# A change to a kernel

A Trainium2 kernel in Tile. Each change is traced through the code before it is run; then its result is given, and at the end why.

## The inputs

The reference program's inputs, by name, type and shape:

~~~text
x: float32 [4, 1024, 256]
ctx_1024: float32 [4, 77, 256]
_lenS2: int32 [4]
L0_attn_ln_w: float32 [256]
L0_attn_ln_b: float32 [256]
L0_attn_Wq: float32 [256, 256]
L0_attn_Wk: float32 [256, 256]
L0_attn_Wv: float32 [256, 512]
L0_attn_conv_q: float32 [256, 4]
L0_attn_conv_k: float32 [256, 4]
L0_attn_conv_v: float32 [512, 4]
L0_attn_Wb: float32 [256, 4]
L0_attn_Wa: float32 [256, 4]
L0_attn_A_log: float32 [4]
L0_attn_dt_bias: float32 [4]
L0_attn_Wg: float32 [256, 512]
L0_attn_norm_w: float32 [128]
L0_attn_Wo: float32 [512, 256]
L0_xattn_Wq: float32 [256, 1024]
L0_xattn_Wk: float32 [256, 1024]
L0_xattn_Wv: float32 [256, 1024]
L0_xattn_Wo: float32 [1024, 256]
L0_xattn_q_norm_w: float32 [64]
L0_xattn_k_norm_w: float32 [64]
L0_ffn_router_w: float32 [8, 256]
L0_ffn_gate_w: float32 [8, 256, 512]
L0_ffn_gate_b: float32 [8, 512]
L0_ffn_up_w: float32 [8, 256, 512]
L0_ffn_up_b: float32 [8, 512]
L0_ffn_down_w: float32 [8, 512, 256]
L0_ffn_down_b: float32 [8, 256]
~~~

## The kernel

This version passes the check below.

~~~python
from contextlib import ExitStack
import numpy as np
import concourse.bass as bass
import concourse.tile as tile
from concourse import mybir
from concourse._compat import with_exitstack
F32 = mybir.dt.float32
I32 = mybir.dt.int32
AF = mybir.ActivationFunctionType
ALU = mybir.AluOpType
AX = mybir.AxisListType
PSUM = bass.MemoryType.PSUM
P = 128
B, T, D = 4, 1024, 256
NS = T // P
KC = D // P
H, HK, HV = 4, 64, 128
DV = H * HV
NCH = (2 * D + DV) // P
NQK = 2 * D // P
KCONV = 4
HALO = KCONV - 1
XH, XD, SC = 16, 64, 77
XC = XH * XD // P
NE, FF = 8, 512
FC = FF // P
EPS = 1e-5
LEVELS = (2, 4, 8, 16, 32, 64)
C_LNW, C_LNB = 0, KC
C_CONV = 2 * KC
C_XQ = C_CONV + NCH * KCONV
C_XK = C_XQ + 1
C_GB = C_XK + 1
C_UB = C_GB + NE * FC
NCOLS = C_UB + NE * FC
R_ALOG, R_DT, R_NW = 0, H, 2 * H
NROWS = 2 * H + HV
K_ID, K_LE, K_GT, K_NGE, K_ONE, K_M1, K_M1T = range(7)
K_LEV = 7
NSQ = K_LEV + len(LEVELS)
N_POS, N_PART, N_HEAD = 0, SC, SC + 1
N_LT = N_HEAD + 2
NNARROW = N_LT + NE * NE
def _consts():
    k = np.arange(P)[:, None]
    c = np.arange(P)[None, :]
    def level(m):
        return (k // m == c // m + 1) & ((c // m) % 2 == 0)
    sq = np.zeros((NSQ, P, P), np.float32)
    sq[K_ID] = k == c
    sq[K_LE] = k <= c
    sq[K_GT] = k > c
    sq[K_NGE] = -1.0 * (c >= k)
    sq[K_ONE] = 1.0
    sq[K_M1] = level(1)
    sq[K_M1T] = level(1).T
    for n, m in enumerate(LEVELS):
        sq[K_LEV + n] = level(m)
    narrow = np.zeros((P, NNARROW), np.float32)
    narrow[:, N_POS : N_POS + SC] = np.arange(SC)
    narrow[:, N_PART] = np.arange(P)
    narrow[:, N_HEAD : N_HEAD + 2] = k // XD == np.arange(2)
    e = np.arange(NE)
    narrow[:, N_LT:] = (e[None, :] < e[:, None]).reshape(-1)
    return np.ascontiguousarray(sq.transpose(1, 0, 2)), narrow
@with_exitstack
def kernel_body(ctx: ExitStack, tc: tile.TileContext, a: dict, out: bass.AP, upto=3):
    nc = tc.nc
    mm = nc.tensor.matmul
    def bc(ap, shape):
        return ap.to_broadcast(shape)
    const = ctx.enter_context(tc.tile_pool(name="const", bufs=1))
    keep = ctx.enter_context(tc.tile_pool(name="keep", bufs=1))
    ps_pool = ctx.enter_context(tc.tile_pool(name="ps", bufs=8, space=PSUM))
    def bank(name):
        return ps_pool.tile([P, 512], F32, tag="bank", name=name)
    sq = const.tile([P, NSQ, P], F32, name="sq")
    nc.sync.dma_start(out=sq, in_=a["consts"])
    nw = const.tile([P, NNARROW], F32, name="nw")
    nc.sync.dma_start(out=nw, in_=a["narrow"])
    cols = const.tile([P, NCOLS], F32, name="cols")
    nc.sync.dma_start(out=cols, in_=a["cols"])
    rows = const.tile([P, NROWS], F32, name="rows")
    nc.sync.dma_start(out=rows, in_=a["rows"])
    ident, le, gt, nge, ones = (sq[:, n, :] for n in (K_ID, K_LE, K_GT, K_NGE, K_ONE))
    nhalf = const.tile([P, 64], F32, name="nhalf")
    nc.gpsimd.memset(nhalf, -0.5)
    xs = []
    for i in range(NS):
        xt = keep.tile([P, B, D], F32, tag=f"xs{i}", name=f"xs{i}")
        nc.sync.dma_start(out=xt, in_=a["x"][:, i * P : (i + 1) * P, :].rearrange("b p d -> p b d"))
        xs.append(xt)
    def rsqrt(pool, src, n, eps, scale, name):
        r = pool.tile([P, n], F32, tag=name, name=name, bufs=4)
        nc.vector.tensor_scalar(r, src, scale, eps, ALU.mult, ALU.add)
        nc.gpsimd.tensor_tensor(r, r, nhalf[:, :n], ALU.pow)
        return r
    def moments(pool, src, name):
        st = pool.tile([P, 6], F32, tag=f"st{name}", name=f"st{name}", bufs=4)
        mv = pool.tile([P, 2], F32, tag=f"mv{name}", name=f"mv{name}", bufs=4)
        nc.vector.bn_stats(st, src)
        nc.vector.bn_aggr(mv, st)
        return mv
    def layernorm(pool, dst, src, name):
        mv = moments(pool, src, name)
        r = rsqrt(pool, mv[:, 1:2], 1, EPS, 1.0, f"rs{name}")
        nc.vector.tensor_scalar(dst, src, mv[:, 0:1], r, ALU.subtract, ALU.mult)
    def dump():
        for i in range(NS):
            nc.sync.dma_start(
                out=out[:, i * P : (i + 1) * P, :].rearrange("b p d -> p b d"), in_=xs[i]
            )
    def interleave(*gens):
        gens = list(gens)
        while gens:
            for g in list(gens):
                if next(g, gens) is gens:
                    gens.remove(g)
    scan_scope, proj_scope = ExitStack(), ExitStack()
    wp = scan_scope.enter_context(tc.tile_pool(name="dw", bufs=1))
    wk = scan_scope.enter_context(tc.tile_pool(name="dwk", bufs=2))
    slab = scan_scope.enter_context(tc.tile_pool(name="dslab", bufs=2))
    pj = proj_scope.enter_context(tc.tile_pool(name="pj", bufs=1, side="right"))
    wqkv = pj.tile([P, KC, NCH * P], F32, name="wqkv")
    wba = pj.tile([P, KC, 2 * H], F32, name="wba")
    off = 0
    for name, n in (("L0_attn_Wq", D), ("L0_attn_Wk", D), ("L0_attn_Wv", DV)):
        nc.scalar.dma_start(
            out=wqkv[:, :, off : off + n], in_=a[name].rearrange("(c p) n -> p c n", p=P)
        )
        off += n
    nc.scalar.dma_start(out=wba, in_=a["wba"].rearrange("(c p) n -> p c n", p=P))
    wg = wp.tile([P, KC, DV], F32, name="wg")
    nc.scalar.dma_start(out=wg, in_=a["L0_attn_Wg"].rearrange("(c p) n -> p c n", p=P))
    wo = wp.tile([P, H, D], F32, name="wo")
    nc.scalar.dma_start(out=wo, in_=a["L0_attn_Wo"].rearrange("(h p) n -> p h n", p=P))
    nega = pj.tile([P, H], F32, name="nega")
    nc.scalar.activation(nega, rows[:, R_ALOG : R_ALOG + H], AF.Exp)
    nc.vector.tensor_scalar(nega, nega, 1e30, -1.0, ALU.min, ALU.mult)
    state = []
    for b in range(B):
        s = wp.tile([P, 2, 2 * HV], F32, tag=f"state{b}", name=f"state{b}")
        nc.gpsimd.memset(s, 0.0)
        state.append(s)
    halo = pj.tile([P, NCH, B, HALO], F32, name="halo")
    nc.gpsimd.memset(halo, 0.0)
    def project(i, made):
        nT = slab.tile([P, KC, B * P], F32, tag="nT", name="nT")
        nrm = []
        for b in range(B):
            n = pj.tile([P, D], F32, tag="nrm", name="nrm", bufs=4)
            layernorm(slab, n, xs[i][:, b, :], "a")
            nrm.append(n)
        for c in range(KC):
            pt = bank("pt")
            for b in range(B):
                nc.tensor.transpose(
                    pt[:, b * P : (b + 1) * P], nrm[b][:, c * P : (c + 1) * P], ident
                )
            yield
            nc.vector.tensor_scalar(
                nT[:, c, :],
                pt,
                cols[:, C_LNW + c : C_LNW + c + 1],
                cols[:, C_LNB + c : C_LNB + c + 1],
                ALU.mult,
                ALU.add,
            )
        pb = bank("pb")
        pba = pb[:, 0 : B * 2 * H].rearrange("p (b n) -> p b n", b=B)
        for b in range(B):
            for kc in range(KC):
                mm(
                    pba[:, b, :],
                    lhsT=nT[:, kc, b * P : (b + 1) * P],
                    rhs=wba[:, kc, :],
                    start=kc == 0,
                    stop=kc == KC - 1,
                )
        yield
        def small(name):
            return slab.tile([P, B, H], F32, tag=name, name=name)
        beta, za, u, s, s2, p, g = (small(n) for n in ("beta", "za", "u", "s", "s2", "p", "g"))
        nc.scalar.activation(beta, pba[:, :, 0:H], AF.Exp, scale=-1.0)
        nc.vector.tensor_tensor(
            za,
            pba[:, :, H : 2 * H],
            bc(rows[:, R_DT : R_DT + H].unsqueeze(1), [P, B, H]),
            ALU.add,
        )
        nc.vector.tensor_scalar_add(beta, beta, 1.0)
        nc.vector.reciprocal(beta, beta)
        nc.vector.scalar_tensor_tensor(u, za, -1.0, za, ALU.mult, ALU.max)
        nc.scalar.activation(u, u, AF.Exp, scale=-1.0)
        nc.vector.tensor_scalar_add(s, u, 2.0)
        nc.vector.reciprocal(s, s)
        nc.vector.tensor_tensor(s, s, u, ALU.mult)
        nc.vector.tensor_tensor(s2, s, s, ALU.mult)
        nc.vector.tensor_scalar_mul(p, s2, 1.0 / 17)
        for k in (15, 13, 11, 9, 7, 5, 3):
            nc.vector.scalar_tensor_tensor(p, p, 1.0 / k, s2, ALU.add, ALU.mult)
        nc.vector.scalar_tensor_tensor(p, p, 1.0, s, ALU.add, ALU.mult)
        nc.vector.tensor_scalar_max(za, za, 0.0)
        nc.vector.scalar_tensor_tensor(g, p, 2.0, za, ALU.mult, ALU.add)
        nc.vector.tensor_tensor(g, g, bc(nega.unsqueeze(1), [P, B, H]), ALU.mult)
        nc.vector.tensor_scalar_max(g, g, -1e30)
        pd = bank("pd")
        for n, m in enumerate((le, gt, ones)):
            mm(
                pd[:, n * B * H : (n + 1) * B * H],
                lhsT=m,
                rhs=g.rearrange("p b h -> p (b h)"),
                start=True,
                stop=True,
            )
        yield
        ex = slab.tile([P, 3, B, H], F32, tag="ex", name="ex")
        nc.scalar.activation(ex.rearrange("p n b h -> p (n b h)"), pd[:, 0 : 3 * B * H], AF.Exp)
        nb, cw, cd = (small(n) for n in ("nb", "cw", "cd"))
        nc.vector.tensor_scalar_mul(nb, beta, -1.0)
        nc.vector.tensor_scalar_mul(cw, ex[:, 0], -1.0)
        nc.vector.tensor_tensor(cd, ex[:, 1], beta, ALU.mult)
        el = slab.tile([P, B, 2], F32, tag="el", name="el")
        whole = ex[:, 2].rearrange("p b (r q) -> p b r q", q=2)
        for par in range(2):
            h0 = par * HK
            nc.vector.tensor_copy(el[h0 : h0 + HK], whole[h0 : h0 + HK, :, :, par])
        chans = []
        for c in range(NCH):
            pp = bank("pp")
            for kc in range(KC):
                mm(
                    pp,
                    lhsT=wqkv[:, kc, c * P : (c + 1) * P],
                    rhs=nT[:, kc, :],
                    start=kc == 0,
                    stop=kc == KC - 1,
                )
            yield
            pre = pj.tile([P, B, HALO + P], F32, tag="pre", name="pre", bufs=3)
            nc.gpsimd.tensor_copy(pre[:, :, 0:HALO], halo[:, c])
            nc.scalar.copy(pre[:, :, HALO:], pp.rearrange("p (b t) -> p b t", b=B))
            nc.gpsimd.tensor_copy(halo[:, c], pre[:, :, P : P + HALO])
            acc = pj.tile([P, B, P], F32, tag="acc", name="acc", bufs=2)
            w0 = C_CONV + c * KCONV
            nc.vector.tensor_scalar_mul(acc, pre[:, :, 0:P], cols[:, w0 : w0 + 1])
            for j in range(1, KCONV):
                nc.vector.scalar_tensor_tensor(
                    acc, pre[:, :, j : j + P], cols[:, w0 + j : w0 + j + 1], acc, ALU.mult, ALU.add
                )
            ch = pj.tile([P, B, P], F32, tag=f"ch{c}", name="ch")
            nc.scalar.activation(ch, acc, AF.Silu)
            chans.append(ch)
        made.update(nT=nT, chans=chans, g=g, ex=ex, nb=nb, cw=cw, cd=cd, el=el)
    def work(name, shape, **kw):
        return wk.tile(shape, F32, tag=name, name=name, **kw)
    def scale(dst, src, by, n):
        nc.gpsimd.tensor_tensor(dst, src, bc(by.unsqueeze(2), [P, H, n]), ALU.mult)
    def prepare(b, made, t):
        g, ex, chans = made["g"], made["ex"], made["chans"]
        pt = bank("ptok")
        for c in range(NQK):
            nc.tensor.transpose(pt[:, c * P : (c + 1) * P], chans[c][:, b, :], ident)
        gm = work("gm", [P, H, P], bufs=1)
        nc.gpsimd.tensor_tensor(
            gm, bc(le.unsqueeze(1), [P, H, P]), bc(g[:, b, :].unsqueeze(2), [P, H, P]), ALU.mult
        )
        yield
        pt3 = pt.rearrange("p (h d) -> p h d", d=HK)
        sqr = work("sqr", [P, 2 * H, HK])
        nc.scalar.activation(sqr, pt3, AF.Square)
        ss = slab.tile([P, 2 * H], F32, tag="ss", name="ss", bufs=4)
        nc.vector.tensor_reduce(ss, sqr, AX.X, ALU.add)
        rr = rsqrt(slab, ss, 2 * H, 1e-6, 1.0, "rr")
        nc.gpsimd.tensor_scalar_mul(rr[:, 0:H], rr[:, 0:H], HK**-0.5)
        pe = bank("pe")
        mm(pe, lhsT=gt, rhs=gm.rearrange("p h t -> p (h t)"), start=True, stop=True)
        ee = work("ee", [P, H, 2, P])
        nc.scalar.activation(ee[:, :, 0, :], pe.rearrange("p (h t) -> p h t", h=H), AF.Exp)
        scale(ee[:, :, 0, :], ee[:, :, 0, :], made["nb"][:, b, :], P)
        nc.gpsimd.tensor_tensor(
            ee[:, :, 1, :], ee[:, :, 0, :], bc(nge.unsqueeze(1), [P, H, P]), ALU.mult
        )
        yield
        qk = work("qk", [P, 2 * H, HK])
        nc.vector.tensor_tensor(qk, pt3, bc(rr.unsqueeze(2), [P, 2 * H, HK]), ALU.mult)
        t["kw"], t["kd"] = work("kw", [P, H, HK], bufs=4), work("kd", [P, H, HK], bufs=4)
        qd = work("qd", [P, H, HK])
        scale(qd, qk[:, :H], ex[:, 0, b, :], HK)
        scale(t["kw"], qk[:, H:], made["cw"][:, b, :], HK)
        scale(t["kd"], qk[:, H:], made["cd"][:, b, :], HK)
        pv = bank("pv")
        for c in range(H):
            nc.tensor.transpose(pv[:, c * P : (c + 1) * P], chans[NQK + c][:, b, :], ident)
        yield
        t["vt"] = work("vt", [P, H, HV], bufs=4)
        nc.scalar.copy(t["vt"].rearrange("p h v -> p (h v)"), pv)
        pq = bank("pq")
        for r in range(2):
            for n, h0 in enumerate((H, 0)):
                nc.tensor.transpose(
                    pq[:, (2 * r + n) * P : (2 * r + n + 1) * P],
                    qk[:, h0 + 2 * r : h0 + 2 * r + 2, :].rearrange("p h d -> p (h d)"),
                    ident,
                )
        yield
        kqT = work("kqT", [P, 2, 2, P])
        nc.scalar.copy(kqT.rearrange("p r n t -> p (r n t)"), pq)
        pqd = bank("pqd")
        for r in range(2):
            nc.tensor.transpose(
                pqd[:, r * P : (r + 1) * P],
                qd[:, 2 * r : 2 * r + 2, :].rearrange("p h d -> p (h d)"),
                ident,
            )
        yield
        t["qdT"] = work("qdT", [P, 2, P], bufs=4)
        nc.scalar.copy(t["qdT"].rearrange("p r t -> p (r t)"), pqd[:, 0 : 2 * P])
        t["bp"] = bp = work("bp", [P, H, 2, P], bufs=4)
        for par in range(2):
            h0 = par * HK
            pk = bank("pk")
            for r in range(2):
                mm(
                    pk[:, r * 2 * P : (r + 1) * 2 * P],
                    lhsT=kqT[h0 : h0 + HK, r, 0, :],
                    rhs=kqT[h0 : h0 + HK, r, :, :].rearrange("p n t -> p (n t)"),
                    start=True,
                    stop=True,
                )
            yield
            nc.vector.tensor_tensor(
                bp.rearrange("p (r q) n t -> p r q (n t)", q=2)[:, :, par, :],
                pk.rearrange("p (r x) -> p r x", r=2),
                ee.rearrange("p (r q) n t -> p r q (n t)", q=2)[:, :, par, :],
                ALU.mult,
            )
    def invert(t):
        bp = t["bp"]
        pw = bank("pw")
        for h in range(H):
            nc.tensor.transpose(pw[:, h * P : (h + 1) * P], bp[:, h, 0, :], ident)
        tr = work("tr", [P, H, P], bufs=4)
        t["tt"] = tt = work("tt", [P, H, P], bufs=4)
        ib = bc(ident.unsqueeze(1), [P, H, P])
        m1, m1t = (bc(sq[:, n, :].unsqueeze(1), [P, H, P]) for n in (K_M1, K_M1T))
        nc.gpsimd.tensor_tensor(tt, bp[:, :, 0, :], m1t, ALU.mult)
        nc.gpsimd.tensor_tensor(tt, tt, ib, ALU.add)
        yield
        nc.vector.tensor_tensor(tr, pw.rearrange("p (h t) -> p h t", h=H), m1, ALU.mult)
        nc.vector.tensor_tensor(tr, tr, ib, ALU.add)
        for n, m in enumerate(LEVELS):
            def half(x, k, m=m):
                return x.rearrange("p h (j k m) -> p h j k m", k=2, m=m)[:, :, :, k, :]
            pl = bank("pl")
            for h in range(H):
                mm(
                    pl[:, h * HK : (h + 1) * HK],
                    lhsT=bp[:, h, 0, :],
                    rhs=half(tr, 0)[:, h],
                    start=True,
                    stop=True,
                )
            p1 = work("p1", [P, H, P], bufs=4)
            nc.gpsimd.memset(half(p1, 1), 0.0)
            yield
            mask = half(sq[:, K_LEV + n : K_LEV + n + 1, :], 0)
            nc.vector.tensor_tensor(
                half(p1, 0),
                pl[:, 0 : H * HK].rearrange("p (h j m) -> p h j m", h=H, m=m),
                bc(mask, [P, H, HK // m, m]),
                ALU.mult,
            )
            pu = bank("pu")
            for h in range(H):
                if m < P // 2:
                    mm(
                        pu[:, h * HK : (h + 1) * HK],
                        lhsT=tt[:, h, :],
                        rhs=half(p1, 0)[:, h],
                        start=True,
                        stop=True,
                    )
                mm(
                    pu[:, (H + h) * HK : (H + h + 1) * HK],
                    lhsT=p1[:, h, :],
                    rhs=half(tt, 1)[:, h],
                    start=True,
                    stop=True,
                )
            yield
            for k, x in ((0, tr), (1, tt)):
                if k == 1 or m < P // 2:
                    nc.vector.tensor_tensor(
                        half(x, k),
                        half(x, k),
                        pu[:, k * H * HK : (k + 1) * H * HK].rearrange(
                            "p (h j m) -> p h j m", h=H, m=m
                        ),
                        ALU.add,
                    )
    def scan(i, b, made, t):
        tt, bp, nT = t["tt"], t["bp"], made["nT"]
        pwt = bank("pwt")
        for h in range(H):
            h0 = (h % 2) * HK
            mm(
                pwt[h0 : h0 + HK, (h // 2) * P : (h // 2 + 1) * P],
                lhsT=t["kw"][:, h, :],
                rhs=tt[:, h, :],
                start=True,
                stop=True,
            )
        yield
        wt = work("wt", [P, 2, P])
        nc.scalar.copy(wt.rearrange("p r t -> p (r t)"), pwt[:, 0 : 2 * P])
        py = bank("py")
        for h in range(H):
            mm(
                py[:, h * HV : (h + 1) * HV],
                lhsT=tt[:, h, :],
                rhs=t["vt"][:, h, :],
                start=h == 0,
                stop=False,
            )
        for r in range(2):
            mm(
                py[:, r * 2 * HV : (r + 1) * 2 * HV],
                lhsT=wt[:, r, :],
                rhs=state[b][:, r, :],
                start=False,
                stop=r == 1,
            )
        yield
        y = work("p1", [P, H, HV], bufs=4)
        nc.vector.tensor_copy(y.rearrange("p h v -> p (h v)"), py)
        po = bank("po")
        for r in range(2):
            mm(
                po[:, r * 2 * HV : (r + 1) * 2 * HV],
                lhsT=t["qdT"][:, r, :],
                rhs=state[b][:, r, :],
                start=r == 0,
                stop=False,
            )
        for h in range(H):
            mm(
                po[:, h * HV : (h + 1) * HV],
                lhsT=bp[:, h, 1, :],
                rhs=y[:, h, :],
                start=False,
                stop=h == H - 1,
            )
        pst = bank("pst")
        for h in range(H):
            h0 = (h % 2) * HK
            mm(
                pst[h0 : h0 + HK, (h // 2) * HV : (h // 2 + 1) * HV],
                lhsT=t["kd"][:, h, :],
                rhs=y[:, h, :],
                start=True,
                stop=True,
            )
        for h in range(H):
            r, q = h // 2, h % 2
            s = state[b][q * HK : (q + 1) * HK, r, q * HV : (q + 1) * HV]
            nc.vector.scalar_tensor_tensor(
                s,
                s,
                made["el"][q * HK : (q + 1) * HK, b, r : r + 1],
                pst[q * HK : (q + 1) * HK, r * HV : (r + 1) * HV],
                ALU.mult,
                ALU.add,
            )
        yield
        po3 = po.rearrange("p (h v) -> p h v", h=H)
        osq = work("sqr", [P, H, HV])
        nc.scalar.activation(osq, po3, AF.Square)
        so = slab.tile([P, H], F32, tag="so", name="so", bufs=4)
        nc.vector.tensor_reduce(so, osq, AX.X, ALU.add)
        ro = rsqrt(slab, so, H, EPS, 1.0 / HV, "ro")
        yield
        pg = bank("pg")
        for kc in range(KC):
            mm(
                pg,
                lhsT=nT[:, kc, b * P : (b + 1) * P],
                rhs=wg[:, kc, :],
                start=kc == 0,
                stop=kc == KC - 1,
            )
        sg = work("sg", [P, H, HV])
        nc.scalar.activation(sg, pg.rearrange("p (h v) -> p h v", h=H), AF.Silu)
        nc.gpsimd.tensor_tensor(
            sg, sg, bc(rows[:, R_NW : R_NW + HV].unsqueeze(1), [P, H, HV]), ALU.mult
        )
        og = work("tr", [P, H, HV], bufs=4)
        nc.vector.tensor_tensor(og, po3, bc(ro.unsqueeze(2), [P, H, HV]), ALU.mult)
        nc.gpsimd.tensor_tensor(og, og, sg, ALU.mult)
        yield
        pot = bank("pot")
        for h in range(H):
            nc.tensor.transpose(pot[:, h * P : (h + 1) * P], og[:, h, :], ident)
        yield
        ot = work("tt", [P, H, P], bufs=4)
        nc.scalar.copy(ot.rearrange("p h t -> p (h t)"), pot)
        px = bank("px")
        for h in range(H):
            mm(px[:, 0:D], lhsT=ot[:, h, :], rhs=wo[:, h, :], start=h == 0, stop=h == H - 1)
        yield
        x1 = work("x1", [P, D])
        nc.vector.scalar_tensor_tensor(x1, xs[i][:, b, :], 2.0, px[:, 0:D], ALU.mult, ALU.add)
        layernorm(slab, xs[i][:, b, :], x1, "b")
    made = [{} for _ in range(NS)]
    interleave(project(0, made[0]))
    for i in range(NS):
        t = [{} for _ in range(B)]
        for b in range(0, B, 2):
            interleave(prepare(b, made[i], t[b]), prepare(b + 1, made[i], t[b + 1]))
        ahead = [project(i + 1, made[i + 1])] if i + 1 < NS else []
        interleave(*ahead, *(invert(t[b]) for b in range(B)))
        interleave(*(scan(i, b, made[i], t[b]) for b in range(B)))
        if i + 2 == NS:
            proj_scope.close()
            xw_scope, xkv_scope = ExitStack(), ExitStack()
            xw = xw_scope.enter_context(tc.tile_pool(name="xw", bufs=1, side="right"))
            xkv = xkv_scope.enter_context(tc.tile_pool(name="xkv", bufs=1, side="right"))
            xwq = xw.tile([P, KC, XH * XD], F32, name="xwq")
            xwo = xw.tile([P, XC, D], F32, name="xwo")
            xwk = xkv.tile([P, KC, XH * XD], F32, name="xwk")
            xwv = xkv.tile([P, KC, XH * XD], F32, name="xwv")
            for w, n in ((xwk, "Wk"), (xwv, "Wv"), (xwq, "Wq"), (xwo, "Wo")):
                nc.sync.dma_start(
                    out=w, in_=a[f"L0_xattn_{n}"].rearrange("(c p) n -> p c n", p=P)
                )
    scan_scope.close()
    if upto == 1:
        xw_scope.close(), xkv_scope.close()
        return dump()
    ew = ctx.enter_context(tc.tile_pool(name="ew", bufs=2))
    def expert_weights(e):
        gw = ew.tile([P, KC, FF], F32, tag="gw", name="gw")
        uw = ew.tile([P, KC, FF], F32, tag="uw", name="uw")
        dw = ew.tile([P, FC, D], F32, tag="dw", name="dw")
        for w, n in ((gw, "gate_w"), (uw, "up_w"), (dw, "down_w")):
            nc.sync.dma_start(out=w, in_=a[f"L0_ffn_{n}"][e].rearrange("(c p) n -> p c n", p=P))
        return gw, uw, dw
    weights = {}
    x_scope = ExitStack()
    xk = x_scope.enter_context(tc.tile_pool(name="xk", bufs=1))
    xp = x_scope.enter_context(tc.tile_pool(name="xp", bufs=2))
    kbd = xk.tile([P, XC, B, 2 * SC], F32, name="kbd")
    nc.gpsimd.memset(kbd, 0.0)
    vs = xk.tile([SC, B, XH * XD], F32, name="vs")
    ctx_scope = ExitStack()
    cp = ctx_scope.enter_context(tc.tile_pool(name="cp", bufs=2))
    cx = cp.tile([SC, B, D], F32, name="cx", bufs=1)
    nc.sync.dma_start(out=cx, in_=a["ctx_1024"].rearrange("b s d -> s b d"))
    leni = cp.tile([P, B], I32, name="leni", bufs=1)
    nc.sync.dma_start(out=leni, in_=a["lens"])
    for e in range(2):
        weights[e] = expert_weights(e)
    lens = xk.tile([P, B], F32, name="lens")
    nc.vector.tensor_copy(lens, leni)
    alive = xk.tile([SC, B], F32, name="alive")
    nc.vector.tensor_scalar(alive, lens[:SC], nw[:SC, N_PART : N_PART + 1], None, ALU.is_gt)
    bias = xk.tile([P, B, SC], F32, name="bias")
    for b in range(B):
        nc.vector.tensor_scalar(
            bias[:, b, :], nw[:, N_POS : N_POS + SC], lens[:, b : b + 1], -1e9, ALU.is_ge, ALU.mult
        )
    wqk = xk.tile([P, 1], F32, name="wqk")
    nc.vector.tensor_tensor(wqk, cols[:, C_XQ : C_XQ + 1], cols[:, C_XK : C_XK + 1], ALU.mult)
    cT = cp.tile([P, KC, B * SC], F32, name="cT", bufs=1)
    for c in range(KC):
        pt = bank("pc")
        for b in range(B):
            nc.tensor.transpose(
                pt[:, b * SC : (b + 1) * SC], cx[:, b, c * P : (c + 1) * P], ident[:SC, :SC]
            )
        nc.vector.tensor_copy(cT[:, c, :], pt[:, 0 : B * SC])
    def context(b):
        def projected(w, j):
            ps = bank("pkv")
            for kc in range(KC):
                mm(
                    ps[:SC, :],
                    lhsT=cT[:, kc, b * SC : (b + 1) * SC],
                    rhs=w[:, kc, j * 512 : (j + 1) * 512],
                    start=kc == 0,
                    stop=kc == KC - 1,
                )
            return ps[:SC, :]
        for j in range(2):
            pv = projected(xwv, j)
            yield
            nc.scalar.copy(vs[:, b, j * 512 : (j + 1) * 512], pv)
        for j in range(2):
            pk = projected(xwk, j)
            yield
            pk3 = pk.rearrange("p (h d) -> p h d", d=XD)
            ksq = cp.tile([SC, XH // 2, XD], F32, tag="ksq", name="ksq")
            nc.scalar.activation(ksq, pk3, AF.Square)
            ks = cp.tile([SC, XH // 2], F32, tag="ks", name="ks")
            nc.vector.tensor_reduce(ks, ksq, AX.X, ALU.add)
            kr = cp.tile([SC, XH // 2], F32, tag="kr", name="kr")
            nc.vector.tensor_scalar(kr, ks, 1.0 / XD, EPS, ALU.mult, ALU.add)
            nc.gpsimd.tensor_tensor(kr, kr, nhalf[:SC, : XH // 2], ALU.pow)
            nc.gpsimd.tensor_scalar_mul(kr, kr, alive[:, b : b + 1])
            kn = cp.tile([SC, XH // 2, XD], F32, tag="kn", name="kn", bufs=4)
            nc.vector.tensor_tensor(kn, pk3, bc(kr.unsqueeze(2), [SC, XH // 2, XD]), ALU.mult)
            yield
            pt = bank("pkt")
            for c in range(4):
                nc.tensor.transpose(
                    pt[:, c * SC : (c + 1) * SC],
                    kn[:, 2 * c : 2 * c + 2, :].rearrange("p h d -> p (h d)"),
                    ident[:SC, :SC],
                )
            yield
            for q in range(2):
                r = slice(q * XD, (q + 1) * XD)
                nc.vector.tensor_scalar_mul(
                    kbd[r, 4 * j : 4 * j + 4, b, q * SC : (q + 1) * SC],
                    pt[r, 0 : 4 * SC].rearrange("p (c s) -> p c s", s=SC),
                    wqk[r],
                )
    interleave(*(context(b) for b in range(B)))
    ctx_scope.close()
    xkv_scope.close()
    xq = x_scope.enter_context(tc.tile_pool(name="xq", bufs=2))
    def queries(i, t):
        xT = xp.tile([P, KC, B * P], F32, tag="xT", name="xT", bufs=1)
        for c in range(KC):
            pt = bank("pxt")
            for b in range(B):
                nc.tensor.transpose(
                    pt[:, b * P : (b + 1) * P], xs[i][:, b, c * P : (c + 1) * P], ident
                )
            yield
            nc.scalar.copy(xT[:, c, :], pt)
        t["qT"] = qT = xq.tile([P, XC, B * P], F32, tag="qT", name="qT")
        pss = bank("pss")
        for c in range(XC):
            pp = bank("pq")
            for kc in range(KC):
                mm(
                    pp,
                    lhsT=xwq[:, kc, c * P : (c + 1) * P],
                    rhs=xT[:, kc, :],
                    start=kc == 0,
                    stop=kc == KC - 1,
                )
            yield
            nc.scalar.copy(qT[:, c, :], pp)
            qsq = xp.tile([P, B * P], F32, tag="qsq", name="qsq")
            nc.scalar.activation(qsq, pp, AF.Square)
            yield
            for b in range(B):
                mm(
                    pss[:, b * XH + 2 * c : b * XH + 2 * c + 2],
                    lhsT=qsq[:, b * P : (b + 1) * P],
                    rhs=nw[:, N_HEAD : N_HEAD + 2],
                    start=True,
                    stop=True,
                )
        ss = xp.tile([P, B, XH], F32, tag="qss", name="qss")
        nc.vector.tensor_copy(ss.rearrange("p b h -> p (b h)"), pss[:, 0 : B * XH])
        t["ss"] = ss
    def attend(i, b, t):
        rq = rsqrt(xp, t["ss"][:, b, :], XH, XD * EPS, 1.0, "rq")
        sc = xq.tile([P, XH, SC], F32, tag="sc", name="sc", bufs=4)
        for c0, n in ((0, 3), (3, 3), (6, 2)):
            ps = bank("psc")
            for c in range(c0, c0 + n):
                mm(
                    ps[:, (c - c0) * 2 * SC : (c - c0 + 1) * 2 * SC],
                    lhsT=t["qT"][:, c, b * P : (b + 1) * P],
                    rhs=kbd[:, c, b, :],
                    start=True,
                    stop=True,
                )
            yield
            nc.vector.tensor_tensor(
                sc[:, 2 * c0 : 2 * (c0 + n), :],
                ps[:, 0 : n * 2 * SC].rearrange("p (h s) -> p h s", s=SC),
                bc(rq[:, 2 * c0 : 2 * (c0 + n)].unsqueeze(2), [P, 2 * n, SC]),
                ALU.mult,
            )
        nc.gpsimd.tensor_tensor(sc, sc, bc(bias[:, b : b + 1, :], [P, XH, SC]), ALU.add)
        yield
        top = xp.tile([P, XH], F32, tag="top", name="top", bufs=4)
        nc.vector.tensor_reduce(top, sc, AX.X, ALU.max)
        nc.vector.tensor_tensor(sc, sc, bc(top.unsqueeze(2), [P, XH, SC]), ALU.subtract)
        nc.scalar.activation(sc, sc, AF.Exp)
        yield
        den = xp.tile([P, XH], F32, tag="den", name="den", bufs=4)
        nc.vector.tensor_reduce(den, sc, AX.X, ALU.add)
        nc.vector.reciprocal(den, den)
        nc.gpsimd.tensor_tensor(sc, sc, bc(den.unsqueeze(2), [P, XH, SC]), ALU.mult)
        yield
        oT = xp.tile([P, XC, P], F32, tag="oT", name="oT", bufs=4)
        for g in range(4):
            pt = bank("pat")
            for h in range(4):
                nc.tensor.transpose(pt[:SC, h * P : (h + 1) * P], sc[:, 4 * g + h, :], ident)
            yield
            aT = xp.tile([SC, 4, P], F32, tag="aT", name="aT", bufs=3)
            if g % 2:
                nc.scalar.copy(aT.rearrange("p h t -> p (h t)"), pt[:SC, :])
            else:
                nc.vector.tensor_copy(aT.rearrange("p h t -> p (h t)"), pt[:SC, :])
            po = bank("pav")
            for h in range(4):
                r = slice((h % 2) * XD, (h % 2 + 1) * XD)
                mm(
                    po[r, (h // 2) * P : (h // 2 + 1) * P],
                    lhsT=vs[:, b, (4 * g + h) * XD : (4 * g + h + 1) * XD],
                    rhs=aT[:, h, :],
                    start=True,
                    stop=True,
                )
            yield
            nc.scalar.copy(oT[:, 2 * g : 2 * g + 2, :].rearrange("p c t -> p (c t)"), po[:, 0 : 2 * P])
        px = bank("pxo")
        for c in range(XC):
            mm(px[:, 0:D], lhsT=oT[:, c, :], rhs=xwo[:, c, :], start=c == 0, stop=c == XC - 1)
        yield
        x2 = xp.tile([P, D], F32, tag="x2", name="x2")
        nc.vector.tensor_tensor(x2, xs[i][:, b, :], px[:, 0:D], ALU.add)
        layernorm(xp, xs[i][:, b, :], x2, "c")
    t = [{} for _ in range(NS)]
    interleave(queries(0, t[0]))
    for i in range(NS):
        ahead = [queries(i + 1, t[i + 1])] if i + 1 < NS else []
        interleave(*ahead, *(attend(i, b, t[i]) for b in range(B)))
    x_scope.close()
    xw_scope.close()
    if upto == 2:
        return dump()
    ek = ctx.enter_context(tc.tile_pool(name="ek", bufs=1))
    ep = ctx.enter_context(tc.tile_pool(name="ep", bufs=2))
    rw = ek.tile([P, KC, NE], F32, name="rw")
    nc.scalar.dma_start(out=rw, in_=a["rwT"].rearrange("(c p) e -> p c e", p=P))
    db = ek.tile([NE, D], F32, name="db")
    nc.scalar.dma_start(out=db, in_=a["L0_ffn_down_b"])
    xTs, pws = [], []
    def route(i):
        xT = ek.tile([P, KC, B * P], F32, tag=f"xT{i}", name="xT3")
        for c in range(KC):
            pt = bank("pet")
            for b in range(B):
                nc.tensor.transpose(
                    pt[:, b * P : (b + 1) * P], xs[i][:, b, c * P : (c + 1) * P], ident
                )
            nc.scalar.copy(xT[:, c, :], pt)
        xTs.append(xT)
        pr = bank("pr")
        lg = pr[:, 0 : B * NE].rearrange("p (b e) -> p b e", b=B)
        for b in range(B):
            for c in range(KC):
                mm(
                    lg[:, b, :],
                    lhsT=xT[:, c, b * P : (b + 1) * P],
                    rhs=rw[:, c, :],
                    start=c == 0,
                    stop=c == KC - 1,
                )
        pw = ek.tile([P, B, NE], F32, tag=f"pw{i}", name="pw")
        red = ep.tile([P, B], F32, tag="red", name="red")
        def over(x):
            return bc(x.unsqueeze(2), [P, B, NE])
        nc.vector.tensor_reduce(red, lg, AX.X, ALU.max)
        nc.vector.tensor_tensor(pw, lg, over(red), ALU.subtract)
        nc.scalar.activation(pw, pw, AF.Exp)
        nc.vector.tensor_reduce(red, pw, AX.X, ALU.add)
        nc.vector.reciprocal(red, red)
        nc.vector.tensor_tensor(pw, pw, over(red), ALU.mult)
        big, same = (ep.tile([P, B, NE, NE], F32, tag=n, name=n) for n in ("big", "same"))
        pj_, pe_ = bc(pw.unsqueeze(2), [P, B, NE, NE]), bc(pw.unsqueeze(3), [P, B, NE, NE])
        lt = nw[:, N_LT : N_LT + NE * NE].rearrange("p (o e j) -> p o e j", o=1, e=NE)
        nc.vector.tensor_tensor(big, pj_, pe_, ALU.is_gt)
        nc.vector.tensor_tensor(same, pj_, pe_, ALU.is_equal)
        nc.vector.tensor_tensor(same, same, bc(lt, [P, B, NE, NE]), ALU.mult)
        nc.vector.tensor_tensor(big, big, same, ALU.add)
        rank = ep.tile([P, B, NE], F32, tag="rank", name="rank")
        nc.vector.tensor_reduce(rank, big, AX.X, ALU.add)
        nc.vector.scalar_tensor_tensor(pw, rank, 1.5, pw, ALU.is_lt, ALU.mult)
        nc.vector.tensor_reduce(red, pw, AX.X, ALU.add)
        nc.vector.tensor_scalar_add(red, red, 1e-9)
        nc.vector.reciprocal(red, red)
        nc.vector.tensor_tensor(pw, pw, over(red), ALU.mult)
        pws.append(pw)
    def output_bias(i):
        pt = bank("ppt")
        for b in range(B):
            mm(
                pt[:NE, b * P : (b + 1) * P],
                lhsT=pws[i][:, b, :],
                rhs=ident,
                start=True,
                stop=True,
            )
        pT = ep.tile([NE, B * P], F32, tag="pT", name="pT")
        nc.scalar.copy(pT, pt[:NE, :])
        for r in range(B // 2):
            px = bank("pdb")
            for j in range(2):
                b = 2 * r + j
                mm(
                    px[:, j * D : (j + 1) * D],
                    lhsT=pT[:, b * P : (b + 1) * P],
                    rhs=db,
                    start=True,
                    stop=True,
                )
            x = xs[i][:, 2 * r : 2 * r + 2, :]
            nc.vector.tensor_tensor(x, x, px.rearrange("p (b d) -> p b d", b=2), ALU.add)
    def hidden(e, i):
        gw, uw, _ = weights[e]
        hT = ep.tile([P, FC, B * P], F32, tag="hT", name="hT")
        for f in range(FC):
            pg, pu = bank("pgt"), bank("pup")
            for ps, w in ((pg, gw), (pu, uw)):
                for c in range(KC):
                    mm(
                        ps,
                        lhsT=w[:, c, f * P : (f + 1) * P],
                        rhs=xTs[i][:, c, :],
                        start=c == 0,
                        stop=c == KC - 1,
                    )
            k = e * FC + f
            sg = ep.tile([P, B * P], F32, tag="sg", name="sge", bufs=3)
            nc.scalar.activation(sg, pg, AF.Silu, bias=cols[:, C_GB + k : C_GB + k + 1])
            nc.vector.scalar_tensor_tensor(
                hT[:, f, :], pu, cols[:, C_UB + k : C_UB + k + 1], sg, ALU.add, ALU.mult
            )
        return hT
    def down(e, i, hT):
        dw = weights[e][2]
        for b in range(B):
            px = bank("pdn")
            for f in range(FC):
                mm(
                    px[:, 0:D],
                    lhsT=hT[:, f, b * P : (b + 1) * P],
                    rhs=dw[:, f, :],
                    start=f == 0,
                    stop=f == FC - 1,
                )
            x = xs[i][:, b, :]
            nc.vector.scalar_tensor_tensor(
                x, px[:, 0:D], pws[i][:, b, e : e + 1], x, ALU.mult, ALU.add
            )
        if e == NE - 1:
            y = ep.tile([P, B, D], F32, tag="y", name="yo")
            for b in range(B):
                layernorm(ep, y[:, b, :], xs[i][:, b, :], "d")
            nc.sync.dma_start(
                out=out[:, i * P : (i + 1) * P, :].rearrange("b p d -> p b d"), in_=y
            )
    last = None
    for e in range(NE):
        if e >= 2:
            weights[e] = expert_weights(e)
        for i in range(NS):
            if e == 0:
                route(i)
            hT = hidden(e, i)
            if e == 0:
                output_bias(i)
            if last:
                down(*last)
            last = (e, i, hT)
    down(*last)
_WHOLE = [
    "x",
    "ctx_1024",
    "L0_attn_Wq",
    "L0_attn_Wk",
    "L0_attn_Wv",
    "L0_attn_Wg",
    "L0_attn_Wo",
    "L0_xattn_Wq",
    "L0_xattn_Wk",
    "L0_xattn_Wv",
    "L0_xattn_Wo",
    "L0_ffn_gate_w",
    "L0_ffn_up_w",
    "L0_ffn_down_w",
    "L0_ffn_down_b",
]
def _laid_out(inputs):
    g = {k: np.asarray(v) for k, v in inputs.items()}
    def columns(v, n):
        return np.asarray(v).reshape(n, P).T
    conv = np.concatenate([g[f"L0_attn_conv_{n}"] for n in "qkv"], axis=0)
    cols = np.concatenate(
        [
            columns(g["L0_attn_ln_w"], KC),
            columns(g["L0_attn_ln_b"], KC),
            conv.reshape(NCH, P, KCONV).transpose(1, 0, 2).reshape(P, NCH * KCONV),
            np.tile(g["L0_xattn_q_norm_w"], P // XD).reshape(P, 1),
            np.tile(g["L0_xattn_k_norm_w"], P // XD).reshape(P, 1),
            columns(g["L0_ffn_gate_b"], NE * FC),
            columns(g["L0_ffn_up_b"], NE * FC),
        ],
        axis=1,
    )
    row = np.concatenate([g["L0_attn_A_log"], g["L0_attn_dt_bias"], g["L0_attn_norm_w"]])
    arrays = {k: g[k] for k in _WHOLE}
    arrays["cols"] = cols
    arrays["rows"] = np.tile(row[None, :], (P, 1))
    arrays["lens"] = np.tile(g["_lenS2"][None, :], (P, 1))
    arrays["wba"] = np.concatenate([g["L0_attn_Wb"], g["L0_attn_Wa"]], axis=1)
    arrays["rwT"] = g["L0_ffn_router_w"].T
    arrays["consts"], arrays["narrow"] = _consts()
    return {f"in_{k}": np.ascontiguousarray(v) for k, v in arrays.items()}
def kernel(**inputs):
    import concourse.bacc as _bacc
    from concourse.bass_utils import run_bass_kernel_spmd as _run
    nc = _bacc.Bacc("TRN2", target_bir_lowering=False, num_devices=1)
    arrays = _laid_out(inputs)
    args = {
        k[3:]: nc.dram_tensor(k, v.shape, mybir.dt.from_np(v.dtype), kind="ExternalInput").ap()
        for k, v in arrays.items()
    }
    out = nc.dram_tensor("out_0", (B, T, D), F32, kind="ExternalOutput").ap()
    with tile.TileContext(nc) as tc:
        kernel_body(tc, args, out)
    r = _run(nc, [arrays], core_ids=[0])
    return r.results[0]["out_0"]
~~~

## The check

Each version is built for the chip and then run in the instruction-level simulator with its race detector on. The run must end, and the outputs must be finite and agree with the reference within bounds. A version can fail by a data race, a semaphore race, a deadlock, NaN or inf, wrong values, a read of memory that it has not written, or a refusal by the build. The simulator fills memory that was never written with NaN and refuses most reads of bytes that still belong to an earlier tile. Tile gives a tile its slot at its first write; tiles of one tag take their slots in the order in which the code first writes them, while other ready work may be reordered; a deadlock over slots is found when the kernel is built.

## Change 1, to the kernel above

~~~diff
--- before.py
+++ after.py
@@ -83,7 +83,7 @@
     rows = const.tile([P, NROWS], F32, name="rows")
     nc.sync.dma_start(out=rows, in_=a["rows"])
     ident, le, gt, nge, ones = (sq[:, n, :] for n in (K_ID, K_LE, K_GT, K_NGE, K_ONE))
-    nhalf = const.tile([P, 64], F32, name="nhalf")
+    nhalf = const.tile([P, XH], F32, name="nhalf")
     nc.gpsimd.memset(nhalf, -0.5)
     xs = []
     for i in range(NS):
@@ -237,7 +237,7 @@
                     stop=kc == KC - 1,
                 )
             yield
-            pre = pj.tile([P, B, HALO + P], F32, tag="pre", name="pre", bufs=3)
+            pre = pj.tile([P, B, HALO + P], F32, tag="pre", name="pre", bufs=2)
             nc.gpsimd.tensor_copy(pre[:, :, 0:HALO], halo[:, c])
             nc.scalar.copy(pre[:, :, HALO:], pp.rearrange("p (b t) -> p b t", b=B))
             nc.gpsimd.tensor_copy(halo[:, c], pre[:, :, P : P + HALO])
@@ -248,7 +248,7 @@
                 nc.vector.scalar_tensor_tensor(
                     acc, pre[:, :, j : j + P], cols[:, w0 + j : w0 + j + 1], acc, ALU.mult, ALU.add
                 )
-            ch = pj.tile([P, B, P], F32, tag=f"ch{c}", name="ch")
+            ch = pj.tile([P, B, P], F32, tag=f"ch{c}", name="ch", bufs=2)
             nc.scalar.activation(ch, acc, AF.Silu)
             chans.append(ch)
         made.update(nT=nT, chans=chans, g=g, ex=ex, nb=nb, cw=cw, cd=cd, el=el)
@@ -261,21 +261,20 @@
         pt = bank("ptok")
         for c in range(NQK):
             nc.tensor.transpose(pt[:, c * P : (c + 1) * P], chans[c][:, b, :], ident)
-        gm = work("gm", [P, H, P], bufs=1)
+        ee = work("ee", [P, H, 2, P])
         nc.gpsimd.tensor_tensor(
-            gm, bc(le.unsqueeze(1), [P, H, P]), bc(g[:, b, :].unsqueeze(2), [P, H, P]), ALU.mult
+            ee[:, :, 1, :], bc(le.unsqueeze(1), [P, H, P]), bc(g[:, b, :].unsqueeze(2), [P, H, P]), ALU.mult
         )
         yield
         pt3 = pt.rearrange("p (h d) -> p h d", d=HK)
-        sqr = work("sqr", [P, 2 * H, HK])
+        sqr = work("sqr", [P, 2 * H, HK], bufs=3)
         nc.scalar.activation(sqr, pt3, AF.Square)
         ss = slab.tile([P, 2 * H], F32, tag="ss", name="ss", bufs=4)
         nc.vector.tensor_reduce(ss, sqr, AX.X, ALU.add)
         rr = rsqrt(slab, ss, 2 * H, 1e-6, 1.0, "rr")
         nc.gpsimd.tensor_scalar_mul(rr[:, 0:H], rr[:, 0:H], HK**-0.5)
         pe = bank("pe")
-        mm(pe, lhsT=gt, rhs=gm.rearrange("p h t -> p (h t)"), start=True, stop=True)
-        ee = work("ee", [P, H, 2, P])
+        mm(pe, lhsT=gt, rhs=ee[:, :, 1, :], start=True, stop=True)
         nc.scalar.activation(ee[:, :, 0, :], pe.rearrange("p (h t) -> p h t", h=H), AF.Exp)
         scale(ee[:, :, 0, :], ee[:, :, 0, :], made["nb"][:, b, :], P)
         nc.gpsimd.tensor_tensor(
@@ -474,7 +473,7 @@
             )
         yield
         po3 = po.rearrange("p (h v) -> p h v", h=H)
-        osq = work("sqr", [P, H, HV])
+        osq = work("sqr", [P, H, HV], bufs=3)
         nc.scalar.activation(osq, po3, AF.Square)
         so = slab.tile([P, H], F32, tag="so", name="so", bufs=4)
         nc.vector.tensor_reduce(so, osq, AX.X, ALU.add)
@@ -489,7 +488,7 @@
                 start=kc == 0,
                 stop=kc == KC - 1,
             )
-        sg = work("sg", [P, H, HV])
+        sg = work("sqr", [P, H, HV], bufs=3)
         nc.scalar.activation(sg, pg.rearrange("p (h v) -> p h v", h=H), AF.Silu)
         nc.gpsimd.tensor_tensor(
             sg, sg, bc(rows[:, R_NW : R_NW + HV].unsqueeze(1), [P, H, HV]), ALU.mult
@@ -512,30 +511,41 @@
         nc.vector.scalar_tensor_tensor(x1, xs[i][:, b, :], 2.0, px[:, 0:D], ALU.mult, ALU.add)
         layernorm(slab, xs[i][:, b, :], x1, "b")
     made = [{} for _ in range(NS)]
+    parts = [[{} for _ in range(B)] for _ in range(NS)]
+    def ready(i, b):
+        while "chans" not in made[i]:
+            yield
+        yield from prepare(b, made[i], parts[i][b])
+    def turn(i, b):
+        if i >= 0:
+            yield from scan(i, b, made[i], parts[i][b])
+        if i + 1 < NS:
+            yield from ready(i + 1, b)
     interleave(project(0, made[0]))
+    interleave(*(ready(0, b) for b in (0, 1)))
     for i in range(NS):
-        t = [{} for _ in range(B)]
-        for b in range(0, B, 2):
-            interleave(prepare(b, made[i], t[b]), prepare(b + 1, made[i], t[b + 1]))
         ahead = [project(i + 1, made[i + 1])] if i + 1 < NS else []
-        interleave(*ahead, *(invert(t[b]) for b in range(B)))
-        interleave(*(scan(i, b, made[i], t[b]) for b in range(B)))
-        if i + 2 == NS:
-            proj_scope.close()
-            xw_scope, xkv_scope = ExitStack(), ExitStack()
-            xw = xw_scope.enter_context(tc.tile_pool(name="xw", bufs=1, side="right"))
-            xkv = xkv_scope.enter_context(tc.tile_pool(name="xkv", bufs=1, side="right"))
-            xwq = xw.tile([P, KC, XH * XD], F32, name="xwq")
-            xwo = xw.tile([P, XC, D], F32, name="xwo")
-            xwk = xkv.tile([P, KC, XH * XD], F32, name="xwk")
-            xwv = xkv.tile([P, KC, XH * XD], F32, name="xwv")
-            for w, n in ((xwk, "Wk"), (xwv, "Wv"), (xwq, "Wq"), (xwo, "Wo")):
-                nc.sync.dma_start(
-                    out=w, in_=a[f"L0_xattn_{n}"].rearrange("(c p) n -> p c n", p=P)
-                )
+        interleave(*(invert(parts[i][b]) for b in (0, 1)), *(turn(i - 1, b) for b in (2, 3)), *ahead)
+        if i + 1 == NS:
+            break
+        interleave(*(invert(parts[i][b]) for b in (2, 3)), *(turn(i, b) for b in (0, 1)))
+    proj_scope.close()
+    xw_scope, xkv_scope = ExitStack(), ExitStack()
+    xw = xw_scope.enter_context(tc.tile_pool(name="xw", bufs=1, side="right"))
+    xkv = xkv_scope.enter_context(tc.tile_pool(name="xkv", bufs=1, side="right"))
+    xwq = xw.tile([P, KC, XH * XD], F32, name="xwq")
+    xwo = xw.tile([P, XC, D], F32, name="xwo")
+    xwk = xkv.tile([P, KC, XH * XD], F32, name="xwk")
+    xwv = xkv.tile([P, KC, XH * XD], F32, name="xwv")
+    for w, n in ((xwk, "Wk"), (xwv, "Wv"), (xwq, "Wq"), (xwo, "Wo")):
+        nc.sync.dma_start(
+            out=w, in_=a[f"L0_xattn_{n}"].rearrange("(c p) n -> p c n", p=P)
+        )
+    interleave(*(invert(parts[i][b]) for b in (2, 3)), *(turn(i, b) for b in (0, 1)))
+    interleave(*(turn(i, b) for b in (2, 3)))
     scan_scope.close()
     if upto == 1:
-        xw_scope.close(), xkv_scope.close()
+        xkv_scope.close(), xw_scope.close()
         return dump()
     ew = ctx.enter_context(tc.tile_pool(name="ew", bufs=2))
     def expert_weights(e):
~~~

### Trace

1. The hunks in the diff's order.
 - `nhalf` shrinks from 64 to `XH` = 16 columns.
 - Tag `pre` goes from 3 to 2 slots; each `ch{c}` goes from 1 to 2.
 - In `prepare`, `gm` disappears; its product is written to `ee[:, :, 1, :]`, so `ee` is first written one segment earlier; the `pe` matmul reads that strided half.
 - Tag `sqr` has 3 slots; `osq` uses it, and `sg` moves from its own tag into it.
 - The driver is rewritten: `ready` and `turn` chain scan of one slab and prepare of the next, interleaved with `invert` and `project`. Projection release and the cross-attention weight loads move after the loop.
 - The `upto == 1` exit swaps two closes; the full run does not take it.

2. Does any reader of `nhalf` exceed 16 columns? `nhalf[:, :n]` is called with n = 1, 2*H = 8, H = 4 and XH = 16; `context` reads `nhalf[:SC, : XH // 2]`, 8 columns. All fit, and the memset covers all 16.

3. Is the new matmul operand legal and written? `rhs=ee[:, :, 1, :]` is [128, 4, 128], 512 moving columns, into `pe`, one 2 KiB bank. A free-dimension stride stays within each partition. The gpsimd product of `le` and `g` writes all 512 elements before the yield. The later `nge` multiply overwrites this half, a write after read on the same tile, and Tile orders it behind the matmul. Within `ee`, half 0 is written by the Exp before it is scaled. This closes.

4. Can tag `sqr` block itself? `sqr` is written and reduced in one segment, `osq` likewise, and `sg` is written and consumed by `og` before the next yield. No tile of this tag is held across a later allocation by its own generator, apart from readiness of the inputs. It closes.

5. Does the space fit? Bytes per partition, rounded to 32:
 - const: 6656 + 576 + 416 + 544 + 64 = 8256. keep: 8 × 4096 = 32768. dw: 4096 + 4096 + 4 × 2048 = 16384.
 - dwk: ee 8192, sqr 6144, qk 4096, kw 4096, kd 4096, qd 2048, vt 8192, kqT 4096, qdT 4096, bp 16384, tr 8192, tt 8192, p1 8192, wt 2048, x1 2048: 90112.
 - dslab: nT 8192, ten small tags 1280, ex 384, el 64, ss/rr/so/ro 512, the layernorm tags 768: 11200.
 - pj: wqkv 8192, wba 64, nega 32, halo 384, nrm 4096, pre 4224, acc 4096, ch 8 × 2 × 2048 = 32768: 53856.
 The total is 212576. The Trainium skill's SBUF page gives about 208 KiB usable. It fits by about 250 bytes. After `proj_scope.close()` the right side needs 32768, less than 53856.

6. Which slab generations are alive together? Before the change, `project(i + 1)` ran beside `invert` of slab i, after every scan of slab i-1, so two generations existed. Now the first interleave of trip i holds `turn(i - 1, b)` for b = 2, 3, `invert` of slab i for b = 0, 1, and `project(i + 1)`. Trip 0: `turn(-1, b)` only prepares slab 0; `project(1)` takes the second `nT` slot. The second interleave scans (0, 0) and (0, 1), then prepares (1, 0) and (1, 1). Scans (0, 2) and (0, 3) have not been emitted yet.
 Trip 1: the list is invert(1,0), invert(1,1), turn(0,2), turn(0,3), project(2). Scans (0,2) and (0,3) read `made[0]`, scans of slab 1 will read `made[1]`, and `project(2)` makes a third. `chans` of slab 0 are finished, so two `ch` slots suffice. What of `nT`?

7. `nT = slab.tile([P, KC, B * P], F32, tag="nT", name="nT")` in a pool of `bufs=2`. The two slots hold nT(0) and nT(1). nT(0) has readers left: the `pg` matmuls of scans (0,2) and (0,3), `lhsT=nT[:, kc, b * P : (b + 1) * P]`. nT(1) is read by all four scans of slab 1, later still. So the first write of nT(2) must wait for those `pg` matmuls. Waiting alone is not a cycle, since other ready work may go ahead. Does any of the needed work sit behind `project(2)`?

8. The tag `bank` ties them. Rounds of the trip-1 interleave:
 - Round 1: scan emits `pwt`; project emits `pt` (c = 0).
 - Round 2: scan emits `py`; project writes nT(2)[:, 0], then emits `pt` (c = 1).
 - Round 3: scan emits `po` and `pst`; project writes nT(2)[:, 1], then `pb = bank("pb")`, whose first write is a matmul with `lhsT=nT[:, kc, ...]`.
 - Round 4: scan does `osq`, `ro`; project, after its yield, emits `pd`.
 - Round 5: scan emits `pg = bank("pg")`.
 Tiles of one tag are first written in code order, so `pg` of scans (0,2) and (0,3) comes after `pb` of project(2). The `pb` matmul needs nT(2); nT(2) needs the slot of nT(0); that slot needs the `pg` matmuls; those need their turn in `bank` after `pb`. The circle closes, however many of the 8 banks are free.

9. Could nT(2) obtain nT(1)'s slot instead? nT(1) is read by scans (1, b), emitted from the second interleave of trip 1 on, later than `pb` as well. Neither slot can come free first.

10. Remaining places. `el` also has 2 slots: el(0) is last read in scan round 3, and el(2) is first written in project's round-5 segment, so it adds no cycle of its own. `tt` of invert(1, 0) may have to wait for tt(0, 2), which `py` last reads in round 2; the first bank that reads the new `tt` is `pu` in round 3, after `py`, so no cycle. `ee` has 2 slots and at most two prepares run together. `kw`, `kd`, `vt`, `qdT` and `bp` have 4 slots: (1, 0) replaces (0, 0), whose scan is finished in the same generator. `made[2]["chans"]` is set inside the first interleave of trip 1, before `ready(2, b)` needs it. These close.

11. Weighing: the space is tight but within the limit, and the new operands are legal. The one fault is the third live generation of `nT` in a two-slot pool, met on trip 1 and independent of timing, because `pb` precedes `pg` in the order of `bank`. The forecast is that building the schedule finds a slot deadlock.

Verdict before the run: it deadlocks (chance of passing: 6 in 100).

### Result

The version deadlocked.

~~~text
DeadlockException: Deadlock detected!
Tile pre_1949 (needed by I-1950, InstTensorCopy from kernel.py::241) is waiting for a slot of tag 'pre' (without tag= or offset=, a tile's tag is its name) of pool 'pj' (bufs=2); all of that tag's slots are held by pre_1835, pre_1883.
Tile nT_1539 (needed by I-1617, InstTensorScalarPtr from kernel.py::161) is waiting for a slot of tag 'nT' (without tag= or offset=, a tile's tag is its name) of pool 'dslab' (bufs=2); all of that tag's slots are held by nT_125, nT_484.
Tile nrm_3938 (needed by I-3946, InstTensorScalarPtr from kernel.py::107) is waiting for a slot of tag 'nrm' (without tag= or offset=, a tile's tag is its name) of pool 'pj' (bufs=4); all of that tag's slots are held by nrm_2739, nrm_2748, nrm_2757, nrm_2766.
Tile mva_5139 (needed by I-5141, InstBNStatsAggregate from kernel.py::102) is waiting for a slot of tag 'mva' (without tag= or offset=, a tile's tag is its name) of pool 'dslab' (bufs=4); all of that tag's slots are held by mva_3940, mva_3949, mva_3958, mva_3967.
Tile p1_1904 (needed by I-1905, InstMemset from kernel.py::364) is waiting for a slot of tag 'p1' (without tag= or offset=, a tile's tag is its name) of pool 'dwk' (bufs=4); all of that tag's slots are held by p1_1696, p1_1705, p1_1814, p1_1823.
Tile sta_6337 (needed by I-6339, InstBNStats from kernel.py::101) is waiting for a slot of tag 'sta' (without tag= or offset=, a tile's tag is its name) of pool 'dslab' (bufs=4); all of that tag's slots are held by sta_5138, sta_5147, sta_5156, sta_5165.
If the tiles on a line above must be live at the same time, raise bufs= for their tag or give some of them another tag.
  line 940, in kernel: with tile.TileContext(nc) as tc:
~~~

## Trying a fix

Steps 6 to 9 found this fault. The message shows it as nT_1539, needed by I-1617, with both slots of `dslab` held by nT_125 and nT_484. A repair must emit the last `pg` reads of `nT` two slabs back before `project`; a third slot costs 4096 bytes, and about 250 are left.

~~~diff
--- before.py
+++ after.py
@@ -526,8 +526,8 @@
     for i in range(NS):
         ahead = [project(i + 1, made[i + 1])] if i + 1 < NS else []
-        interleave(*(invert(parts[i][b]) for b in (0, 1)), *(turn(i - 1, b) for b in (2, 3)), *ahead)
+        interleave(*(invert(parts[i][b]) for b in (0, 1)), *(turn(i - 1, b) for b in (2, 3)))
         if i + 1 == NS:
             break
-        interleave(*(invert(parts[i][b]) for b in (2, 3)), *(turn(i, b) for b in (0, 1)))
+        interleave(*(invert(parts[i][b]) for b in (2, 3)), *(turn(i, b) for b in (0, 1)), *ahead)
     proj_scope.close()
     xw_scope, xkv_scope = ExitStack(), ExitStack()
~~~

With `project(i + 1)` in the second interleave, every scan of slab i-1 stands earlier in the code, so two `nT` generations suffice. `ready` waits there until `chans` is set. Two inverts, two turns and the projection hold five banks across yields, six at a peak; `tt`, `bp` and `p1` stay at four. Space is unchanged, and the margin stays at about 250 bytes. Chance of passing: 87 in 100.

The patched version passed the check.

The run confirms that two `nT` slots suffice once `project(i + 1)` follows the scans of slab i-1, and that the layout fits; it was not run on a chip. The patch cures the fault, giving up `project` beside the trip's first `invert` pair. The cause's "must" is too strong: a third slot also fits if `ch` takes over the work of `acc`, freeing 4096 bytes.

## Why change 1 failed

The deciding rule, stated with the check, is that tiles of one tag are first written in code order: `pb` comes before the `pg` of the older scans in `bank`, whichever banks are free. The message does not print this link; it follows from the code and that rule. In the passing kernel `project(i + 1)` began after all scans of slab i-1, so two sets sufficed.

On a chip. The build stops while the instructions are being ordered, so no program exists and nothing reaches a chip.

The trace in hindsight. The forecast was right, by the true cause. Steps 7 and 8 decided it and hold: `nT` has a third generation for its two slots, and `pb` stands ahead of `pg` in `bank`. Step 9 is borne out by both holders named in the message. Step 8 rests on the stated order rule, not on a guess. The deadlock message settled neither the `el` nor the `tt` doubt of step 10. The patched version passed with the same pools, so its layout fits; that does not prove each figure of the sum in step 5. It changes the order too, so it does not test step 10's reasoning about the old order.

To carry over. When a reordered driver starts a producer before an older slab's last readers have been emitted, count the live generations of each shared tile against its slots. Where they exceed the slots, check whether, in any tag that both sides use (here `bank`), a tile that the producer fills from its new tile is first written in the code before a tile that those readers need.
